# A change to a kernel

A Trainium2 kernel in Tile for eight cores. Each change is traced through the code before it is run; then its result is given, and at the end why.

## The inputs

From the reference program:

~~~python
kernel_name = 'mk_adaln_attn_ffn_d1_seqx_r4_553b1d'
~~~

The reference program's inputs, by name, type and shape, before any split over the cores:

~~~text
x: bfloat16 [8, 512, 256]
cond_1024: bfloat16 [8, 256]
L0_cond_Wx: bfloat16 [256, 256]
L0_cond_Wh: bfloat16 [256, 256]
L0_cond_b: bfloat16 [256]
L0_attn_A_log: bfloat16 [64]
L0_attn_D: bfloat16 [256]
L0_attn_C_re: bfloat16 [256, 64]
L0_attn_C_im: bfloat16 [256, 64]
L0_attn_log_dt: bfloat16 [256]
L0_cond2_W_f: bfloat16 [256, 256]
L0_cond2_b_f: bfloat16 [256]
L0_cond2_W_i: bfloat16 [256, 256]
L0_cond2_b_i: bfloat16 [256]
L0_cond2_W_h: bfloat16 [256, 256]
L0_cond2_b_h: bfloat16 [256]
L0_ffn_router_w: bfloat16 [256, 16]
L0_ffn_router_b: bfloat16 [16]
L0_ffn_w_gate: bfloat16 [16, 256, 352]
L0_ffn_w_up: bfloat16 [16, 256, 352]
L0_ffn_w_down: bfloat16 [16, 352, 256]
L0_ffn_sw_gate: bfloat16 [256, 352]
L0_ffn_sw_up: bfloat16 [256, 352]
L0_ffn_sw_down: bfloat16 [352, 256]
~~~

## The kernel

This version passes the check below.

~~~python
import ml_dtypes
import numpy as np
import concourse.bass as bass
import concourse.tile as tile
from concourse import mybir
from concourse.kernels.custom_comms.mesh import tile_mesh_allgather_device
from concourse.replica_groups import get_cc_xor_peer_info
F32, F16, BF = mybir.dt.float32, mybir.dt.float16, mybir.dt.bfloat16
U32, U16, I32 = mybir.dt.uint32, mybir.dt.uint16, mybir.dt.int32
AF = mybir.ActivationFunctionType
OP = mybir.AluOpType
AX = mybir.AxisListType
SYNC = mybir.DependencyInfo(mybir.DependencyClass.Sync, mybir.DependencyReason.DATA)
NOSYNC = mybir.DependencyInfo(mybir.DependencyClass.NoSync, mybir.DependencyReason.SCHED_ONLY)
GROUPS = [list(range(8))]
ALL = ("core_a", "core_b", "hbm")
WARM = 18
NSEG = 64
E = 16
NT = 23
CAP = 640.0
TOL = 2.0 ** -8
NFIX = 16
LATE = 3
OOB = 2000.0
def input_shard_spec():
    return {
        "x": (ALL, None, None),
        "cond_1024": (ALL, None),
        "L0_attn_C_re": (ALL, None),
        "L0_attn_log_dt": (ALL,),
    }
def _tables():
    p = np.arange(128)
    base = 8 * (p % 64) + p // 64
    kk = np.arange(512)
    fwd = np.zeros((128, 4, 1024), np.float16)
    for g in range(4):
        t = base + 2 * g
        ang = np.pi * ((t[:, None] * (2 * kk[None, :] + 1)) % 2048) / 1024.0
        fwd[:, g, :512] = np.cos(ang)
        fwd[:, g, 512:] = np.sin(ang)
    l = np.arange(512)
    inv = np.zeros((128, 8, 512), np.float16)
    for q in range(4):
        k = 128 * q + p
        ang = np.pi * ((l[None, :] * (2 * k[:, None] + 1)) % 2048) / 1024.0
        inv[:, q, :] = np.cos(ang)
        inv[:, 4 + q, :] = np.sin(ang)
    return fwd, inv, base.astype(np.float32)
def kernel(tc, ins, outs):
    nc = tc.nc
    V, S, P, G, D = nc.vector, nc.scalar, nc.tensor, nc.gpsimd, nc.sync
    fwd_np, inv_np, base_np = _tables()
    fwd_d = nc.inline_tensor(fwd_np, name="dft_fwd")
    inv_d = nc.inline_tensor(inv_np, name="dft_inv")
    eyeb_d = nc.inline_tensor(np.eye(128).astype(ml_dtypes.bfloat16), name="eye_b")
    c_tri, c_base, c_row, c_iota, c_thr, c_tau, c_dst, c_g2, c_p = 0, 128, 256, 384, 400, 404, 428, 432, 440
    cst_np = np.zeros((128, 441), np.float32)
    cst_np[:, c_tri:c_tri + 128] = np.triu(np.ones((128, 128)), 1)
    cst_np[:, c_base:c_base + 128] = base_np
    cst_np[:, c_row:c_row + 128] = np.arange(128)
    cst_np[:, c_iota:c_iota + E] = np.arange(E)
    cst_np[:, c_thr:c_thr + 4] = 128 * np.arange(4)
    cst_np[:, c_tau:c_tau + NT] = np.arange(NT)
    cst_np[:, c_dst:c_dst + 4] = 8 * np.arange(128)[:, None] + 2 * np.arange(4)[None, :] + 1 - OOB
    cst_np[:, c_g2:c_g2 + 8] = (np.arange(2)[:, None] + 2 * np.arange(4)[None, :]).reshape(8)
    cst_np[:, c_p] = np.arange(128)
    cst_d = nc.inline_tensor(cst_np, name="consts")
    lower = (np.arange(8)[None, :] < np.arange(8)[:, None]).astype(np.float32)
    mask_d = nc.inline_tensor(np.tile(lower, (1, 128)), name="lowmask")
    xin, out = ins["x"], outs[0]
    pid = nc.sync.partition_id()
    with tc.sbuf_pool(name="sb", bufs=1) as sb, tc.sbuf_pool(name="wk", bufs=2) as wk, \
            tc.psum_pool(name="ps", bufs=1) as ps:
        turns = []
        def pt(tag, shape=(128, 512), dt=F32, name=None):
            if tag == "u":
                tag = "bk"[len(turns) % 2]
                turns.append(tag)
            return ps.tile(list(shape), dt, tag=tag, bufs=2, name=name or "ps_" + tag)
        x_t = sb.tile([128, 4, 256], BF, name="x_t")
        D.dma_start(out=x_t[:], in_=xin[0].rearrange("(i p) d -> p i d", p=128))
        eyeb = sb.tile([128, 128], BF, name="eyeb")
        S.dma_start(out=eyeb[:], in_=eyeb_d[:, :])
        Wx = sb.tile([128, 2, 256], BF, name="Wx")
        D.dma_start(out=Wx[:], in_=ins["L0_cond_Wx"].rearrange("(k p) h -> p k h", p=128))
        Wh = sb.tile([128, 2, 256], BF, name="Wh")
        S.dma_start(out=Wh[:], in_=ins["L0_cond_Wh"].rearrange("(k p) h -> p k h", p=128))
        brow = sb.tile([128, 256], BF, name="brow")
        G.memset(brow[:], 0.0)
        row0 = sb.tile([2, 128], BF, name="row0")
        D.dma_start(out=row0[:], in_=ins["cond_1024"][0].rearrange("(k p) -> k p", p=128))
        G.dma_start(out=brow[0:1, :], in_=ins["L0_cond_b"].rearrange("(o d) -> o d", o=1))
        dtb = sb.tile([128, 16], BF, name="dtb")
        alb = sb.tile([128, 1], BF, name="alb")
        for h in range(2):
            D.dma_start(out=alb[64 * h:64 * h + 64, :], in_=ins["L0_attn_A_log"].rearrange("(n o) -> n o", o=1))
            D.dma_start(out=dtb[64 * h:64 * h + 64, :],
                        in_=ins["L0_attn_log_dt"][16 * h:16 * h + 16].rearrange("(o m) -> o m", o=1).to_broadcast([64, 16]))
        rows = sb.tile([8, 128], BF, name="rows")
        for i, n in enumerate(["L0_attn_D", "L0_cond2_b_f", "L0_cond2_b_i", "L0_cond2_b_h"]):
            G.dma_start(out=rows[2 * i:2 * i + 2, :], in_=ins[n].rearrange("(k p) -> k p", p=128))
        cst = sb.tile([128, 441], F32, name="cst")
        D.dma_start(out=cst[:], in_=cst_d[:, :])
        C16 = sb.tile([16, 2, 64], BF, name="C16")
        G.dma_start(out=C16[:], in_=ins["L0_attn_C_re"].rearrange("(h m) n -> m h n", h=2))
        fwd = sb.tile([128, 4, 1024], F16, name="fwd", tag="fwd")
        D.dma_start(out=fwd[:], in_=fwd_d[:, :, :])
        gw_n = {}
        for n in ("W_f", "W_i", "W_h"):
            gw_n[n] = sb.tile([128, 2, 256], BF, name="n" + n)
            D.dma_start(out=gw_n[n][:], in_=ins["L0_cond2_" + n].rearrange("(k p) d -> p k d", p=128))
        inv = sb.tile([128, 8, 512], F16, name="inv", tag="inv")
        D.dma_start(out=inv[:], in_=inv_d[:, :, :])
        lmask = sb.tile([128, 8], F32, name="lmask")
        D.dma_start(out=lmask[:], in_=mask_d[bass.ds(pid, 1), :].rearrange("o (p r) -> (o p) r", p=128))
        rw = sb.tile([128, 2, E], BF, name="rw")
        D.dma_start(out=rw[:], in_=ins["L0_ffn_router_w"].rearrange("(k p) e -> p k e", p=128))
        rbp = sb.tile([128, E], BF, name="rbp")
        G.memset(rbp[:], 0.0)
        D.dma_start(out=rbp[0:1, :], in_=ins["L0_ffn_router_b"].rearrange("(o e) -> o e", o=1))
        wg = sb.tile([128, E + 1, 2, 352], BF, name="wg")
        wu = sb.tile([128, E + 1, 2, 352], BF, name="wu")
        wd = sb.tile([128, E + 1, 3, 256], BF, name="wd")
        G.memset(wd[96:128, :, 2, :], 0.0)
        for (t, n) in ((wg, "gate"), (wu, "up")):
            D.dma_start(out=t[:, E, :, :], in_=ins["L0_ffn_sw_" + n].rearrange("(k p) f -> p k f", p=128))
        D.dma_start(out=wd[:, E, 0:2, :], in_=ins["L0_ffn_sw_down"][0:256].rearrange("(k p) f -> p k f", p=128))
        D.dma_start(out=wd[0:96, E, 2, :], in_=ins["L0_ffn_sw_down"][256:352])
        for e in range(E):
            D.dma_start(out=wg[:, e, :, :], in_=ins["L0_ffn_w_gate"][e].rearrange("(k p) f -> p k f", p=128))
            D.dma_start(out=wu[:, e, :, :], in_=ins["L0_ffn_w_up"][e].rearrange("(k p) f -> p k f", p=128))
            D.dma_start(out=wd[:, e, 0:2, :], in_=ins["L0_ffn_w_down"][e, 0:256].rearrange("(k p) f -> p k f", p=128))
            if e % 4 == 3:
                D.dma_start(out=wd[0:96, e - 3:e + 1, 2, :], in_=ins["L0_ffn_w_down"][e - 3:e + 1, 256:352].rearrange("e p f -> p e f"))
        ones_s = sb.tile([128, 128], BF, name="ones_s")
        V.memset(ones_s[:], 1.0)
        ones4 = sb.tile([128, 256], BF, name="ones4")
        V.memset(ones4[:], 1.0)
        zero = sb.tile([128, 512], F32, name="zero")
        G.memset(zero[:], 0.0)
        rw32 = sb.tile([128, 2, E], F32, name="rw32")
        G.tensor_copy(out=rw32[:], in_=rw[:])
        epsb = sb.tile([128, 1], F32, name="epsb")
        V.memset(epsb[:], 1e-8)
        xP = sb.tile([128, 2, 8, NSEG + 3], BF, name="xP")
        V.memset(xP[:, :, :, 0:3], 0.0)
        xT = xP[:, :, :, 3:]
        for h in range(2):
            px = pt("a", (128, 512), BF, "px")
            for i in range(4):
                P.transpose(px[:, 128 * i:128 * i + 128], x_t[:, i, 128 * h:128 * h + 128], eyeb[:])
            dst, src = xT[:, h].rearrange("p s k -> p k s"), px[:].rearrange("p (k s) -> p k s", s=8)
            if h:
                S.activation(out=dst, in_=src, func=AF.Copy)
            else:
                V.tensor_copy(out=dst, in_=src)
        h0v = sb.tile([128, 2], F32, name="h0v")
        vec = sb.tile([128, 8], F32, name="vec")
        Dv, bfv, biv, bhv = (vec[:, 2 * i:2 * i + 2] for i in range(4))
        eyeh = sb.tile([128, 128], F16, name="eyeh")
        V.tensor_copy(out=eyeh[:], in_=eyeb[:])
        hA = [sb.tile([128, 2, 2, 32], F16, name=f"hs{i}") for i in range(2)]
        uT = sb.tile([128, 2, 8, NSEG], F16, name="uT")
        latest = {}
        def seq(engine, inst):
            if engine in latest:
                tc.add_manual_dep(inst.ins, latest[engine].ins.name, NOSYNC, reason="in the order written")
            latest[engine] = inst
            return inst
        def mm(*args, **kw):
            return seq("PE", P.matmul(*args, skip_group_check=True, **kw))
        def turn_pe(*args):
            return seq("PE", P.transpose(*args))
        def act(**kw):
            return seq("ACT", S.activation(**kw))
        u4 = sb.tile([128, 4, 256], F16, name="u4")
        todo = []
        def fft_turn(U, g):
            pu = pt("a", (128, 256), F16, "pu")
            for h in range(2):
                turn_pe(pu[:, 128 * h:128 * h + 128],
                        uT[:, h, 2 * g:2 * g + 2, :].rearrange("p s k -> p (s k)"), eyeh[:])
            V.tensor_copy(out=u4[:, g, :], in_=pu[:])
            todo.extend((U, g, q) for q in (0, 4, 1, 5, 2, 6, 3, 7))
        def fft_queue(n):
            for U, g, q in todo[:n]:
                mm(U[q % 4][:, q // 4, :], lhsT=fwd[:, g, 128 * q:128 * q + 128], rhs=u4[:, g, :],
                   start=(g == 0 and q < 4), stop=(g == 3))
            del todo[:n]
        trib = sb.tile([128, 128], BF, name="trib")
        V.tensor_copy(out=trib[:], in_=cst[:, c_tri:c_tri + 128])
        i128 = sb.tile([128, 128], BF, name="i128")
        V.tensor_copy(out=i128[:], in_=cst[:, c_row:c_row + 128])
        alpha = sb.tile([128, 1], F32, name="alpha")
        dts = sb.tile([128, 16], F32, name="dts")
        nad = sb.tile([128, 16], F32, name="nad")
        arg2 = sb.tile([128, 16, 2, 4], F32, name="arg2")
        E2r = sb.tile([128, 16, 2, 4], F32, name="E2r")
        E2 = sb.tile([128, 16, 2, 2, 4], F16, name="E2")
        V.memset(E2[:], 0.0)
        E1 = sb.tile([128, 16, 2, 64], F16, name="E1", tag="e4")
        Kt = sb.tile([128, 4, 32], F16, name="Kt")
        Kmy = sb.tile([128, 256], F16, name="Kmy")
        Kall = sb.tile([128, 8, 256], F16, name="Kall")
        gwT = {}
        diagD = sb.tile([128, 2, 128], BF, name="diagD")
        def k_scales():
            pv = pt("k", (128, 8), BF, "pv")
            turn_pe(pv[:], rows[:], eyeb[0:8, 0:8])
            V.tensor_copy(out=vec[:], in_=pv[:])
            pc = pt("k", (128, 16), BF, "pc")
            turn_pe(pc[:], C16[:].rearrange("m h n -> m (h n)"), eyeb[0:16, 0:16])
            act(out=alpha[:], in_=alb[:], func=AF.Exp)
            act(out=dts[:], in_=dtb[:], func=AF.Exp)
            V.tensor_scalar(out=nad[:], in0=dts[:], scalar1=alpha[:], scalar2=-1.0, op0=OP.mult, op1=OP.mult)
            V.tensor_tensor(out=arg2[:].rearrange("p m s g -> p m (s g)"), in0=nad[:].unsqueeze(2).to_broadcast([128, 16, 8]),
                            in1=cst[:, c_g2:c_g2 + 8].unsqueeze(1).to_broadcast([128, 16, 8]), op=OP.mult)
            return pc
        def k_phases(pc):
            act(out=E2r[:], in_=arg2[:], func=AF.Exp)
            for h in range(2):
                half = slice(64 * h, 64 * h + 64)
                V.tensor_tensor(out=E2[half, :, h].rearrange("p m s g -> p m (s g)"), in0=E2r[half].rearrange("p m s g -> p m (s g)"),
                                in1=pc[half].unsqueeze(2).to_broadcast([64, 16, 8]), op=OP.mult)
        def k_rates(c):
            arg1 = wk.tile([128, 2, 64], F32, name="arg1", bufs=3)
            V.tensor_tensor(out=arg1[:], in0=nad[:, 2 * c:2 * c + 2].unsqueeze(2).to_broadcast([128, 2, 64]),
                            in1=cst[:, c_base:c_base + 64].unsqueeze(1).to_broadcast([128, 2, 64]), op=OP.mult)
            act(out=E1[:, 2 * c:2 * c + 2, 0, :], in_=arg1[:], func=AF.Exp)
            V.tensor_copy(out=E1[:, 2 * c:2 * c + 2, 1, :], in_=E1[:, 2 * c:2 * c + 2, 0, :])
        kps = {}
        def k_times(part):
            if part == 0:
                kps["pk"] = pt("k", (128, 16, 2, 2, 4), F32, "pk")
            pk = kps["pk"]
            for m in range(4 * part, 4 * part + 4):
                mm(pk[:, m].rearrange("p h s g -> p (h s g)"), lhsT=E1[:, m].rearrange("p s k -> p (s k)"),
                   rhs=E2[:, m].rearrange("p h s g -> p (h s g)"), start=(m == 0), stop=(m == 15))
            if part == 3:
                for s2 in range(2):
                    half = slice(64 * s2, 64 * s2 + 64)
                    for h in range(2):
                        V.tensor_copy(out=Kt[half, :, 16 * h:16 * h + 16].rearrange("p g m -> p m g"), in_=pk[half, :, h, s2, :])
        def k_spectrum(part):
            if part == 0:
                kps["pkf"] = pt("k", (128, 8, 32), F32, "pkf")
            pkf = kps["pkf"]
            for q in (part,):
                for g in range(4):
                    mm(pkf[:, q, :], lhsT=fwd[:, g, 128 * q:128 * q + 128], rhs=Kt[:, g, :],
                       start=(q == 0 and g == 0), stop=(g == 3))
            if part == 7:
                V.tensor_scalar(out=Kmy[:], in0=pkf[:].rearrange("p q m -> p (q m)"), scalar1=1.0 / 512.0, scalar2=None, op0=OP.mult)
                tile_mesh_allgather_device(tc, Kall[:], Kmy[:], "R p f -> S p R f", replica_groups=GROUPS)
        def gate_weights(n):
            gwT[n] = sb.tile([128, 2, 256], BF, name="T" + n)
            pw = pt("a", (128, 2, 256), BF, "pw")
            for k in range(2):
                for h in range(2):
                    turn_pe(pw[:, k, 128 * h:128 * h + 128], gw_n[n][:, h, 128 * k:128 * k + 128], eyeb[:])
            V.tensor_copy(out=gwT[n][:], in_=pw[:])
        xw = [pt("t", (128, 8, 2, 32), F32, f"xw{i}") for i in range(2)]
        def x_part(i, part):
            m, k = part // 3, part % 3
            if k < 2:
                mm(xw[i][:, :, m, :], lhsT=Wx[:, k, 128 * m:128 * m + 128], rhs=xT[:, k, :, 32 * i:32 * i + 32],
                   start=(part == 0), stop=False)
            else:
                mm(xw[i][:, :, m, :], lhsT=brow[:, 128 * m:128 * m + 128], rhs=ones4[:].rearrange("p (s k) -> p s k", k=32),
                   start=False, stop=False)
        between = {2 * j: [] for j in range(WARM + 9)}
        between.update({2 * j + 1: [] for j in range(WARM + 9)})
        def at(j, i, f, *args):
            between[2 * j + i].append(lambda: f(*args))
        def scales():
            kps["pc"] = k_scales()
        at(2, 1, scales)
        at(4, 0, lambda: k_phases(kps["pc"]))
        for c in range(8):
            at(4 + (c + 1) // 2, (c + 1) % 2, k_rates, c)
        for c in range(6):
            at(11 + c, 1, x_part, 0, c)
            at(4 + c, 1, x_part, 1, c)
        for c in range(4):
            at(8 + c, 0, k_times, c)
        for c in range(8):
            at(12 + c, 0, k_spectrum, c)
        U = []
        def start_fft():
            U.extend(pt("u", (128, 2, 256), F32, f"U{i}") for i in range(4))
        at(WARM + 2, 1, start_fft)
        at(WARM, 0, gate_weights, "W_f")
        at(WARM, 1, gate_weights, "W_i")
        at(WARM + 1, 0, gate_weights, "W_h")
        for g in range(4):
            at(WARM + 2 * g + 2, 1, fft_turn, U, g)
            if g < 3:
                for b in range(4):
                    at(WARM + 2 * g + 3 + b // 2, b % 2, fft_queue, 2)
        def fill(i, j, m):
            if m == 0:
                pr[i, j // 2] = pt("ab"[i], (128, 2, 2, 32), F32, "pr")
            o = pr[i, j // 2][:, :, m, :]
            c = 3 + (j - WARM) // 8 + 32 * i
            s = (j - WARM) % 8
            for k in range(2):
                mm(o, lhsT=Wx[:, k, 128 * m:128 * m + 128], rhs=xP[:, k, s:s + 2, c:c + 32], start=(m == 0 and k == 0), stop=False)
            mm(o, lhsT=brow[:, 128 * m:128 * m + 128], rhs=ones_s[:, 0:64].rearrange("p (s k) -> p s k", s=2), start=False, stop=False)
        guess = sb.tile([128, 2, NSEG], F16, name="guess")
        prev = None
        pr = {}
        for i in range(2):
            for m in range(2):
                fill(i, 0, m)
        for j in range(WARM + 8):
            a = max(0, -(-(WARM - j) // 8))
            d = j - WARM
            nxt = hA[(j + 1) % 2]
            if j == WARM:
                G.tensor_copy(out=guess[:].rearrange("p m (h k) -> p h m k", h=2), in_=prev[:])
            for i in range(2):
                c0 = a if i == 0 else 0
                pre = pr[i, j // 2][:, j % 2] if j < WARM else xw[i][:, d]
                if prev is not None:
                    for k in range(2):
                        for m in range(2):
                            mm(pre[:, m, c0:], lhsT=Wh[:, k, 128 * m:128 * m + 128], rhs=prev[:, i, k, c0:],
                               start=False, stop=(k == 1))
                act(out=nxt[:, i, :, c0:], in_=pre[:, :, c0:], func=AF.Tanh)
                if j >= WARM:
                    V.tensor_copy(out=uT[:, :, d, 32 * i:32 * i + 32], in_=nxt[:, i])
                if j // 2 * 2 + 2 < WARM:
                    fill(i, j // 2 * 2 + 2, j % 2)
                if i == 1 and j == 0:
                    ph = pt("t", (128, 2), BF, "ph")
                    turn_pe(ph[:], row0[:], eyeb[0:2, 0:2])
                    V.tensor_copy(out=h0v[:], in_=ph[:])
                    for t in hA:
                        V.tensor_copy(out=t[:, 0, :, 0:3], in_=h0v[:].unsqueeze(2).to_broadcast([128, 2, 3]))
                for f in between[2 * j + i]:
                    f()
            prev = nxt
        for f in between[2 * (WARM + 8)] + between[2 * (WARM + 8) + 1]:
            f()
        fft_queue(32)
        for h in range(2):
            V.tensor_scalar(out=diagD[:, h, :], in0=eyeb[:], scalar1=Dv[:, h:h + 1], scalar2=None, op0=OP.mult)
        gap = sb.tile([128, 2, NSEG - 1], F32, name="gap")
        G.tensor_tensor(out=gap[:], in0=guess[:, :, 1:NSEG], in1=uT[:, :, 7, 0:NSEG - 1], op=OP.subtract)
        G.tensor_tensor(out=gap[:], in0=gap[:], in1=gap[:], op=OP.mult)
        worst = sb.tile([128, 1], F32, name="worst")
        V.reduce_max(out=worst[:], in_=gap[:].rearrange("p m k -> p (m k)"), axis=AX.X)
        bad = sb.tile([128, 1], BF, name="bad")
        V.tensor_scalar(out=bad[:], in0=worst[:], scalar1=TOL * TOL, scalar2=None, op0=OP.is_gt)
        pbad = pt("t", (1, 1), F32, "pbad")
        P.matmul(pbad[:], lhsT=bad[:], rhs=ones_s[:, 0:1], start=True, stop=True)
        nbad = sb.tile([1, 1], I32, name="nbad")
        V.tensor_copy(out=nbad[:], in_=pbad[:])
        apart = nc.values_load(nbad[:], min_val=0, max_val=128,
                               skip_runtime_bounds_check_because="a count of at most 128 partitions")
        Us = sb.tile([128, 4, 2, 256], F16, name="Us", tag="e4")
        Y = sb.tile([128, 2, 4, 256], F16, name="Y", tag="Y")
        x1 = sb.tile([128, 2, 512], F16, name="x1")
        dummy = sb.tile([1, 4], F32, name="dummy")
        def conv(U, preload):
            if preload:
                S.activation(out=dummy[:, 0:1], in_=uT[0:1, 0, 7, 63:64], func=AF.Sigmoid)
            x1p = [pt("a", (128, 512), F32, "x1p") for h in range(2)]
            for h in range(2):
                P.matmul(x1p[h][:], lhsT=eyeb[:], rhs=xT[:, h].rearrange("p s k -> p k s"), start=True, stop=False)
                P.matmul(x1p[h][:], lhsT=diagD[:, h, :], rhs=uT[:, h].rearrange("p s k -> p k s"), start=False, stop=False)
            for i in range(4):
                S.activation(out=Us[:, i], in_=U[i][:], func=AF.Copy)
                uu = Us[:, i].rearrange("p c (r m) -> p c r m", m=32)
                kc, ks = (Kall[:, :, 32 * q:32 * q + 32].unsqueeze(1).to_broadcast([128, 2, 8, 32]) for q in (i, 4 + i))
                tA = wk.tile([128, 2, 256], F16, name="tA")
                tB = wk.tile([128, 2, 256], F16, name="tB")
                V.tensor_tensor(out=tA[:].rearrange("p c (r m) -> p c r m", m=32), in0=uu, in1=kc, op=OP.mult)
                (G if i % 2 == 1 else V).tensor_tensor(out=tB[:].rearrange("p c (r m) -> p c r m", m=32), in0=uu, in1=ks, op=OP.mult)
                V.tensor_tensor(out=Y[:, 0, i], in0=tA[:, 0], in1=tB[:, 1], op=OP.subtract)
                V.tensor_tensor(out=Y[:, 1, i], in0=tB[:, 0], in1=tA[:, 1], op=OP.add)
            if preload:
                scrap = pt("t", (128, 512), F32, "scrap")
                for i in range(3):
                    P.matmul(scrap[:], lhsT=eyeh[:], rhs=Us[:, i].rearrange("p c m -> p (c m)"), start=True, stop=True)
            for i in range(4):
                for c in range(2):
                    for h in range(2):
                        P.matmul(x1p[h][:], lhsT=Y[:, c, i, 128 * h:128 * h + 128], rhs=inv[:, 4 * c + i, :],
                                 start=False, stop=(i == 3 and c == 1))
            S.activation(out=x1[:, 0], in_=x1p[0][:], func=AF.Copy)
            V.tensor_copy(out=x1[:, 1], in_=x1p[1][:])
        conv(U, True)
        with tc.If(apart > 0):
            hc = sb.tile([128, 2], F16, name="hc")
            V.tensor_copy(out=hc[:], in_=h0v[:])
            with tc.For_i(0, NSEG) as kk:
                for s in range(8):
                    pr1 = pt("a", (128, 2), F32, "pr1")
                    for m in range(2):
                        cols = slice(128 * m, 128 * m + 128)
                        for k in range(2):
                            P.matmul(pr1[:, m:m + 1], lhsT=Wx[:, k, cols], rhs=xT[:, k, s, bass.ds(kk, 1)],
                                     start=(m == 0 and k == 0), stop=False, skip_group_check=True)
                        P.matmul(pr1[:, m:m + 1], lhsT=brow[:, cols], rhs=ones_s[:, 0:1], start=False, stop=False,
                                 skip_group_check=True)
                        for k in range(2):
                            P.matmul(pr1[:, m:m + 1], lhsT=Wh[:, k, cols], rhs=hc[:, k:k + 1], start=False, stop=(k == 1),
                                     skip_group_check=True)
                    S.activation(out=hc[:], in_=pr1[:], func=AF.Tanh)
                    V.tensor_copy(out=uT[:, :, s, bass.ds(kk, 1)], in_=hc[:].unsqueeze(2))
            U = [pt("u", (128, 2, 256), F32, f"V{i}") for i in range(4)]
            for g in range(4):
                fft_turn(U, g)
            fft_queue(32)
            conv(U, False)
        hT = sb.tile([128, 2, 512], F32, name="hT", tag="Y")
        hi = sb.tile([128, 2, 512], F16, name="hi")
        gt = sb.tile([128, 16, 512], F32, name="gt", tag="big")
        sf, si, gs, tc1, lnf, L, Gs, Q = ([gt[:, 2 * n + m, :] for m in range(2)] for n in range(8))
        Pn, r = si, Gs
        for m in range(2):
            pg = {}
            for n, tg in (("W_f", "u"), ("W_i", "u"), ("W_h", "t")):
                pg[n] = pt(tg, (128, 512), F32, "pg" + n)
                for k in range(2):
                    P.matmul(pg[n][:], lhsT=gwT[n][:, k, 128 * m:128 * m + 128], rhs=x1[:, k, :],
                             start=(k == 0), stop=(k == 1))
            S.activation(out=sf[m], in_=pg["W_f"][:], func=AF.Sigmoid, bias=bfv[:, m:m + 1])
            last_sig = S.activation(out=si[m], in_=pg["W_i"][:], func=AF.Sigmoid, bias=biv[:, m:m + 1])
            V.scalar_tensor_tensor(out=gs[m], in0=sf[m], scalar=epsb[:], in1=si[m], op0=OP.add, op1=OP.add)
            V.scalar_tensor_tensor(out=sf[m], in0=gs[m], scalar=epsb[:], in1=sf[m], op0=OP.mult, op1=OP.add)
            V.scalar_tensor_tensor(out=tc1[m], in0=pg["W_h"][:], scalar=bhv[:, m:m + 1], in1=si[m],
                                   op0=OP.add, op1=OP.mult)
        load_ln = S.preload_act_table_set("natural_log_exp_and_others")
        tc.add_manual_dep(load_ln.ins, last_sig.ins.name, NOSYNC, reason="one table switch")
        for m in range(2):
            ln = S.activation(out=gs[m], in_=gs[m], func=AF.Ln)
            tc.add_manual_dep(ln.ins, load_ln.ins.name, NOSYNC, reason="one table switch")
            ln = S.activation(out=lnf[m], in_=sf[m], func=AF.Ln)
            tc.add_manual_dep(ln.ins, load_ln.ins.name, NOSYNC, reason="one table switch")
            V.tensor_tensor_scan(out=L[m], data0=lnf[m], data1=gs[m], initial=0.0, op0=OP.add, op1=OP.subtract)
        for m in range(2):
            S.activation(out=r[m], in_=gs[m], func=AF.Exp, scale=-1.0)
            G.tensor_tensor(out=tc1[m], in0=tc1[m], in1=r[m], op=OP.mult)
            (G if m else V).tensor_tensor(out=sf[m], in0=sf[m], in1=r[m], op=OP.mult)
        for m in range(2):
            S.activation(out=Pn[m], in_=L[m], func=AF.Exp, scale=-1.0, bias=L[m][:, 511:512])
            S.activation(out=Q[m], in_=L[m], func=AF.Exp)
        for m in range(2):
            V.tensor_tensor_scan(out=Gs[m], data0=tc1[m], data1=sf[m], initial=0.0, op0=OP.add, op1=OP.mult)
            V.tensor_tensor(out=Gs[m], in0=Gs[m], in1=Pn[m], op=OP.mult)
            V.scalar_tensor_tensor(out=hT[:, m], in0=Q[m], scalar=h0v[:, m:m + 1], in1=Gs[m], op0=OP.mult, op1=OP.add)
            S.activation(out=hi[:, m], in_=hT[:, m], func=AF.Copy)
        pl = pt("t", (128, 4, E), F32, "pl")
        for i in range(4):
            P.matmul(pl[:, i, :], lhsT=ones_s[:], rhs=rbp[:], start=(i == 0), stop=False, skip_group_check=True)
        for k in range(2):
            for i in range(4):
                last_pl = P.matmul(pl[:, i, :], lhsT=hT[:, k, 128 * i:128 * i + 128], rhs=rw32[:, k, :],
                         start=False, stop=(k == 1), skip_group_check=True)
        htok = sb.tile([128, 4, 256], F16, name="htok")
        pht = pt("a", (128, 4, 256), F16, "pht")
        for k in range(2):
            for i in range(4):
                x = P.transpose(pht[:, i, 128 * k:128 * k + 128], hi[:, k, 128 * i:128 * i + 128], eyeh[:])
                tc.add_manual_dep(x.ins, last_pl.ins.name, NOSYNC, reason="router first")
        for i2 in range(2):
            S.activation(out=htok[:, 2 * i2:2 * i2 + 2, :], in_=pht[:, 2 * i2:2 * i2 + 2, :], func=AF.Copy)
        m8 = sb.tile([128, 4, 8], F32, name="m8")
        i8 = sb.tile([128, 4, 8], U32, name="i8")
        for i in range(4):
            V.max(out=m8[:, i, :], in_=pl[:, i, :])
        for i in range(4):
            V.max_index(out=i8[:, i, :], in_max=m8[:, i, :], in_values=pl[:, i, :])
        ix = sb.tile([128, 2, 4], F32, name="ix")
        V.tensor_copy(out=ix[:], in_=i8[:, :, 0:2].rearrange("p i k -> p k i"))
        iota = cst[:, c_iota:c_iota + E]
        oh = sb.tile([128, 2, 4, E], F32, name="oh")
        V.tensor_tensor(out=oh[:], in0=iota.unsqueeze(1).unsqueeze(1).to_broadcast([128, 2, 4, E]),
                        in1=ix[:].unsqueeze(3).to_broadcast([128, 2, 4, E]), op=OP.is_equal)
        Mb = sb.tile([128, 4, E], BF, name="Mb")
        V.tensor_tensor(out=Mb[:], in0=oh[:, 0], in1=oh[:, 1], op=OP.add)
        ptot = pt("a", (128, E), F32, "ptot")
        for i in range(4):
            P.matmul(ptot[:], lhsT=ones_s[:], rhs=Mb[:, i, :], start=(i == 0), stop=(i == 3))
        ppos = pt("t", (128, 4, E), F32, "ppos")
        P.matmul(ppos[:], lhsT=trib[:], rhs=Mb[:], start=True, stop=False, skip_group_check=True)
        for i in range(3):
            for i2 in range(i + 1, 4):
                last_pos = P.matmul(ppos[:, i2, :], lhsT=ones_s[:], rhs=Mb[:, i, :], start=False, stop=(i == 2), skip_group_check=True)
        gtm = sb.tile([128, E, 4], F32, name="gtm")
        V.tensor_tensor(out=gtm[:], in0=ptot[:].unsqueeze(2).to_broadcast([128, E, 4]),
                        in1=cst[:, c_thr:c_thr + 4].unsqueeze(1).to_broadcast([128, E, 4]), op=OP.is_gt)
        ntl = sb.tile([128, E], F32, name="ntl")
        V.reduce_sum(out=ntl[:], in_=gtm[:], axis=AX.X)
        tend = sb.tile([128, E], F32, name="tend")
        V.tensor_tensor_scan(out=tend[:], data0=ntl[:], data1=zero[:, 0:E], initial=0.0, op0=OP.add, op1=OP.add)
        gst = sb.tile([128, E], F32, name="gst")
        V.tensor_tensor(out=gst[:], in0=tend[:], in1=ntl[:], op=OP.subtract)
        gsl = sb.tile([128, 4, E], F32, name="gsl")
        V.scalar_tensor_tensor(out=gsl[:], in0=gst[:].unsqueeze(1).to_broadcast([128, 4, E]), scalar=128.0, in1=ppos[:],
                               op0=OP.mult, op1=OP.add)
        etm = sb.tile([128, E], F32, name="etm")
        V.tensor_scalar(out=etm[:], in0=tend[:], scalar1=cst[:, c_p:c_p + 1], scalar2=None, op0=OP.is_le)
        etc = sb.tile([128, 1], F32, name="etc")
        V.reduce_sum(out=etc[:], in_=etm[:], axis=AX.X)
        etb = sb.tile([128, 1], BF, name="etb")
        V.tensor_copy(out=etb[:], in_=etc[:])
        pet = pt("a", (1, 32), F32, "pet")
        P.matmul(pet[:], lhsT=etb[:], rhs=eyeb[:, 0:32], start=True, stop=True)
        slot = sb.tile([128, 2, 4], F32, name="slot")
        tmp = sb.tile([128, 2, 4, E], F32, name="slot_tmp")
        V.tensor_tensor(out=tmp[:], in0=oh[:], in1=gsl[:].unsqueeze(1).to_broadcast([128, 2, 4, E]), op=OP.mult)
        V.reduce_sum(out=slot[:], in_=tmp[:], axis=AX.X)
        eti = sb.tile([1, NT], I32, name="eti")
        V.tensor_copy(out=eti[:], in_=pet[:, 0:NT])
        firsts = {}
        def tile_slots(t0, t1):
            n = t1 - t0
            tau = cst[:, c_tau + t0:c_tau + t1]
            aa = sb.tile([128, 2, n, 4], F32, name=f"aa{t0}")
            for k in range(2):
                V.scalar_tensor_tensor(out=aa[:, k], in0=tau.unsqueeze(2).to_broadcast([128, n, 4]), scalar=-128.0,
                                       in1=slot[:, k].unsqueeze(1).to_broadcast([128, n, 4]), op0=OP.mult, op1=OP.add)
            V.scalar_tensor_tensor(out=aa[:], in0=aa[:], scalar=-128.0, in1=aa[:], op0=OP.mult, op1=OP.max)
            last = V.tensor_tensor(out=stau[:, t0:t1], in0=aa[:, 0], in1=aa[:, 1], op=OP.min)
            in0t = sb.tile([128, n, 4], F32, name=f"in0t{t0}")
            V.tensor_tensor(out=in0t[:], in0=aa[:, 0], in1=aa[:, 1], op=OP.is_lt)
            firsts[t0] = in0t
            V.tensor_tensor(out=rdst[:, t0:t1], in0=cst[:, c_dst:c_dst + 4].unsqueeze(1).to_broadcast([128, n, 4]), in1=in0t[:],
                            op=OP.subtract)
            return last
        stau = sb.tile([128, NT, 4], BF, name="stau")
        rdst = sb.tile([128, NT, 4], F16, name="rdst")
        routed = tile_slots(0, NFIX)
        def load_experts(t0, t1):
            _, regs = nc.values_load_multi_w_load_instructions(
                eti[0:1, t0:t1], engines=[mybir.EngineType.PE], min_val=0, max_val=E,
                skip_runtime_bounds_check_because="a count of at most 16 thresholds")
            return list(regs)
        ev = dict(zip(range(NFIX), load_experts(0, NFIX)))
        ET = mybir.EngineType
        def tile_exists(t):
            return nc.values_load(eti[0:1, t:t + 1], engines=[ET.PE, ET.Activation, ET.DVE, ET.Pool], min_val=0, max_val=E,
                                  skip_runtime_bounds_check_because="a count of at most 16 thresholds") < E
        more = tile_exists(NFIX)
        cnt = sb.tile([128, E], F32, name="cnt")
        x = V.tensor_copy(out=cnt[:], in_=ptot[:])
        tc.add_manual_dep(x.ins, routed.ins.name, NOSYNC, reason="routing first")
        call = sb.tile([128, 8, E], F32, name="call")
        tile_mesh_allgather_device(tc, call[:], cnt[:], "R p f -> S p R f", replica_groups=GROUPS)
        dl = sb.tile([128, 4, E], F32, name="dl")
        x = V.tensor_tensor(out=dl[:], in0=pl[:], in1=m8[:, :, 0:1].to_broadcast([128, 4, E]), op=OP.subtract)
        ex = sb.tile([128, 4, E], F32, name="ex")
        last_exp = S.activation(out=ex[:], in_=dl[:], func=AF.Exp)
        basep = sb.tile([128, 4, 256], F32, name="basep", tag="e4")
        acts = sb.tile([128, 3, 512], BF, name="acts")
        for f in range(3):
            w_f = min(128, 352 - 128 * f)
            pgt = pt("u", (128, 512), F32, "pgt")
            pup = pt("u", (128, 512), F32, "pup")
            for (pp_, w_) in ((pgt, wg), (pup, wu)):
                for k in range(2):
                    x = P.matmul(pp_[0:w_f, :], lhsT=w_[:, E, k, 128 * f:128 * f + w_f], rhs=hi[:, k, :], start=(k == 0), stop=(k == 1))
                    tc.add_manual_dep(x.ins, (last_pl if f < 1 else last_pos).ins.name, NOSYNC, reason="routing first")
            sg = wk.tile([128, 512], BF, name="sg", bufs=2)
            sl = S.activation(out=sg[0:w_f, :], in_=pgt[0:w_f, :], func=AF.Silu)
            tc.add_manual_dep(sl.ins, last_exp.ins.name, NOSYNC, reason="one table switch")
            su = wk.tile([128, 512], BF, name="su", bufs=2)
            S.activation(out=su[0:w_f, :], in_=pup[0:w_f, :], func=AF.Copy)
            G.tensor_tensor(out=acts[0:w_f, f, :], in0=su[0:w_f, :], in1=sg[0:w_f, :], op=OP.mult)
        comb = nc.dram_tensor("comb", [1024, 256], BF)
        for h in range(2):
            D.dma_start(out=comb[512 * h:512 * h + 512, :].rearrange("(p r) c -> p (r c)", p=128), in_=zero[:].bitcast(BF))
        acts5 = [sb.tile([128, 384], BF, name=f"act{i}") for i in range(5)]
        for t in acts5:
            G.memset(t[:, 352:384], 0.0)
        pidx = pt("t", (128, NT, 2), F32, "pidx")
        P.matmul(pidx[:].rearrange("p t c -> p (t c)"), lhsT=zero[:, 0:64].bitcast(BF), rhs=zero[:, 0:NT].bitcast(BF),
                 start=True, stop=False, skip_group_check=True)
        scat = []
        late = sb.tile([128, 4 + 6 * LATE, 128], F16, name="late", tag="fwd")
        toks = late[:, 0:4, :]
        for i in range(4):
            x = V.tensor_scalar(out=toks[:, i, :], in0=i128[:], scalar1=4.0, scalar2=float(i), op0=OP.mult, op1=OP.add)
            tc.add_manual_dep(x.ins, routed.ins.name, NOSYNC, reason="routing first")
        turned, late_y = {}, {}
        wsel = sb.tile([128, LATE, 4, 2], F16, name="wsel")
        def is_late(t):
            return NFIX - LATE <= t < NFIX
        def work(t, shape, dt, name, bufs):
            return wk.tile(shape, dt, name=name, bufs=bufs) if t < NFIX else wk.tile(shape, dt, name=name + "_over", bufs=1)
        def dispatch(t):
            Pm = work(t, [128, 4, 128], F16, "Pm", 3)
            V.tensor_tensor(out=Pm[:], in0=i128[:].unsqueeze(1).to_broadcast([128, 4, 128]),
                            in1=stau[:, t, :].unsqueeze(2).to_broadcast([128, 4, 128]), op=OP.is_equal)
            pxs = pt("a", (128, 2, 128), F32, "pxs")
            for k in range(2):
                for i in range(4):
                    P.matmul(pxs[:, k, :], lhsT=htok[:, i, 128 * k:128 * k + 128], rhs=Pm[:, i, :],
                             start=(k == 0 and i == 0), stop=(i == 3), skip_group_check=True)
            for i in range(4):
                n = 2 if is_late(t) else 1
                P.matmul(pidx[:, t, 0:n], lhsT=Pm[:, i, :], rhs=wsel[:, t - NFIX + LATE, i, :] if is_late(t) else rdst[:, t, i:i + 1],
                         start=False, stop=(i == 3), skip_group_check=True)
            Xs = work(t, [128, 2, 128], BF, "Xs", 3)
            S.activation(out=Xs[:], in_=pxs[:], func=AF.Copy)
            return Xs
        def upgate(t, Xs):
            pgt = pt("u", (128, 352), F32, "pgt")
            pup = pt("u", (128, 352), F32, "pup")
            for (pp_, w_) in ((pgt, wg), (pup, wu)):
                for k in range(2):
                    P.matmul(pp_[:], lhsT=Xs[:, k, :], rhs=w_[:, bass.ds(ev[t], 1), k, :].rearrange("p o f -> p (o f)"),
                             start=(k == 0), stop=(k == 1))
            sg = work(t, [128, 352], BF, "sgr", 3)
            S.activation(out=sg[:], in_=pgt[:], func=AF.Silu)
            act = acts5[t % 3] if t < NFIX else acts5[3 + t % 2]
            V.tensor_tensor(out=act[:, 0:352], in0=pup[:], in1=sg[:], op=OP.mult)
            return act,
        def turn(t, act):
            pat = pt("t", (128, 3, 128), BF, "pat")
            for f in range(3):
                P.transpose(pat[:, f, :], act[:, 128 * f:128 * f + 128], eyeb[:])
            actT = work(t, [128, 3, 128], BF, "actT", 3)
            V.tensor_copy(out=actT[:], in_=pat[:])
            if is_late(t):
                l0 = 4 + 6 * (t - NFIX + LATE)
                tok = wk.tile([128, 1], U32, name="tok", bufs=2)
                tokf = wk.tile([128, 1], F32, name="tokf", bufs=2)
                V.tensor_scalar(out=tok[:], in0=pidx[:, t, 0:1], scalar1=OOB, scalar2=None, op0=OP.add)
                V.tensor_scalar(out=tok[:], in0=tok[:], scalar1=1, scalar2=None, op0=OP.logical_shift_right)
                V.tensor_copy(out=tokf[:], in_=tok[:])
                turned[t] = late[:, l0:l0 + 4, :]
                V.tensor_scalar(out=turned[t], in0=toks, scalar1=tokf[:], scalar2=None, op0=OP.is_equal)
            return actT,
        def down(t, actT):
            py = pt("a", (128, 256), F32, "py")
            for f in range(3):
                P.matmul(py[:], lhsT=actT[:, f, :], rhs=wd[:, bass.ds(ev[t], 1), f, :].rearrange("p o f -> p (o f)"),
                         start=(f == 0), stop=(f == 2))
            if is_late(t):
                wsl = wk.tile([128, 1], F32, name="wsl", bufs=LATE)
                V.tensor_copy(out=wsl[:], in_=pidx[:, t, 1:2])
                l0 = 8 + 6 * (t - NFIX + LATE)
                late_y[t] = late[:, l0:l0 + 2, :].rearrange("p a c -> p (a c)")
                S.activation(out=late_y[t], in_=py[:], func=AF.Copy, scale=wsl[:])
                return
            dsti = work(t, [128, 1], U32, "dsti", 4)
            V.tensor_scalar(out=dsti[:], in0=pidx[:, t, 0:1], scalar1=OOB, scalar2=None, op0=OP.add)
            ysb = work(t, [128, 256], BF, "ysb", 4)
            S.activation(out=ysb[:], in_=py[:], func=AF.Copy)
            scat.append(G.indirect_dma_start(out=comb[:, :], out_offset=bass.IndirectOffsetOnAxis(ap=dsti[:], axis=0),
                                             in_=ysb[:], in_offset=None, bounds_check=1023, oob_is_err=False))
        def shared_down(i2):
            po = pt("u", (128, 2, 256), F32, "po")
            for ii in range(2):
                i = 2 * i2 + ii
                for k in range(2):
                    P.matmul(po[:, ii, 128 * k:128 * k + 128], lhsT=x1[:, k, 128 * i:128 * i + 128], rhs=eyeh[:],
                             start=(ii == 0 and k == 0), stop=False, skip_group_check=True)
                    P.matmul(po[:, ii, 128 * k:128 * k + 128], lhsT=hi[:, k, 128 * i:128 * i + 128], rhs=eyeh[:],
                             start=False, stop=False, skip_group_check=True)
                for f in range(3):
                    w_f = min(128, 352 - 128 * f)
                    P.matmul(po[:, ii, :], lhsT=acts[0:w_f, f, 128 * i:128 * i + 128], rhs=wd[0:w_f, E, f, :],
                             start=False, stop=(f == 2), skip_group_check=True)
            S.activation(out=basep[:, 2 * i2:2 * i2 + 2, :], in_=po[:], func=AF.Copy)
        def experts(t0, t1, i0, i1, st):
            for it in range(i0, i1):
                if t0 <= it - 3:
                    down(it - 3, *st.pop(it - 3))
                if t0 <= it - 2 < t1:
                    st[it - 2] = turn(it - 2, *st[it - 2])
                if t0 <= it - 1 < t1:
                    st[it - 1] = upgate(it - 1, st[it - 1])
                if it < t1:
                    st[it] = dispatch(it)
                if it in (1, 2):
                    shared_down(it - 1)
        st = {}
        experts(0, NFIX, 0, NFIX - LATE, st)
        Z = sb.tile([128, 4], F32, name="Z")
        zi = V.reduce_sum(out=Z[:], in_=ex[:], axis=AX.X)
        tc.add_manual_dep(zi.ins, routed.ins.name, NOSYNC, reason="routing first")
        t2e = sb.tile([128, 4, E], F32, name="t2e")
        zi = V.tensor_tensor(out=t2e[:], in0=ex[:], in1=oh[:, 1], op=OP.mult)
        tc.add_manual_dep(zi.ins, routed.ins.name, NOSYNC, reason="routing first")
        e2 = sb.tile([128, 4], F32, name="e2")
        V.reduce_sum(out=e2[:], in_=t2e[:], axis=AX.X)
        den = sb.tile([128, 4], F32, name="den")
        V.scalar_tensor_tensor(out=den[:], in0=Z[:], scalar=1e-9, in1=e2[:], op0=OP.mult, op1=OP.add)
        V.tensor_scalar(out=den[:], in0=den[:], scalar1=1.0, scalar2=None, op0=OP.add)
        v = sb.tile([128, 2, 4], F32, name="v")
        V.reciprocal(out=v[:, 0, :], in_=den[:])
        V.tensor_tensor(out=v[:, 1, :], in0=v[:, 0, :], in1=e2[:], op=OP.mult)
        offm = sb.tile([128, E, 8], F32, name="offm")
        V.tensor_tensor(out=offm[:], in0=call[:].rearrange("p r e -> p e r"),
                        in1=lmask[:].unsqueeze(1).to_broadcast([128, E, 8]), op=OP.mult)
        off = sb.tile([128, E], F32, name="off")
        V.reduce_sum(out=off[:], in_=offm[:], axis=AX.X)
        pos = sb.tile([128, 4, E], F32, name="pos")
        V.scalar_tensor_tensor(out=pos[:], in0=gst[:].unsqueeze(1).to_broadcast([128, 4, E]), scalar=-128.0, in1=gsl[:],
                               op0=OP.mult, op1=OP.add)
        V.tensor_tensor(out=pos[:], in0=pos[:], in1=off[:].unsqueeze(1).to_broadcast([128, 4, E]), op=OP.add)
        V.tensor_scalar(out=pos[:], in0=pos[:], scalar1=CAP, scalar2=None, op0=OP.is_lt)
        wt = sb.tile([128, 2, 4], F32, name="wt")
        V.tensor_tensor(out=tmp[:], in0=oh[:], in1=pos[:].unsqueeze(1).to_broadcast([128, 2, 4, E]), op=OP.mult)
        V.reduce_sum(out=wt[:], in_=tmp[:], axis=AX.X)
        V.tensor_tensor(out=wt[:], in0=wt[:], in1=v[:], op=OP.mult)
        dgw = sb.tile([128, 2, 4, 128], F16, name="dgw")
        for k in range(2):
            for i in range(4):
                V.tensor_scalar(out=dgw[:, k, i, :], in0=eyeh[:], scalar1=wt[:, k, i:i + 1], scalar2=None, op0=OP.mult)
        w01 = sb.tile([128, 4], F32, name="w01")
        V.tensor_tensor(out=w01[:], in0=wt[:, 0], in1=wt[:, 1], op=OP.subtract)
        wl = sb.tile([128, LATE, 4], F32, name="wl")
        V.tensor_tensor(out=wl[:], in0=firsts[0][:, NFIX - LATE:], in1=w01[:].unsqueeze(1).to_broadcast([128, LATE, 4]), op=OP.mult)
        V.tensor_copy(out=wsel[:, :, :, 0], in_=rdst[:, NFIX - LATE:NFIX, :])
        V.tensor_tensor(out=wsel[:, :, :, 1], in0=wl[:], in1=wt[:, 1].unsqueeze(1).to_broadcast([128, LATE, 4]), op=OP.add)
        def overflow(t):
            t1 = min(t + 2, NT)
            ev.update(zip(range(t, t1), load_experts(t, t1)))
            experts(t, t1, t, t1 + 3, {})
            if t1 < NT:
                with tc.If(tile_exists(t1)):
                    overflow(t1)
        with tc.If(more):
            tile_slots(NFIX, NT)
            overflow(NFIX)
        experts(0, NFIX, NFIX - LATE, NFIX, st)
        for a in range(len(scat)):
            for b in range(a):
                tc.declare_no_dep(scat[a].ins, scat[b].ins, reason="their rows are disjoint")
        crow = sb.tile([128, 8, 256], BF, name="crow", tag="inv")
        ld = D.dma_start(out=crow[:], in_=comb[:, :].rearrange("(p r) c -> p r c", p=128))
        for a in scat:
            tc.add_manual_dep(ld.ins, a.ins.name, SYNC, reason="rows scattered")
        experts(0, NFIX, NFIX, NFIX + 3, st)
        mine = sb.tile([128, 4, 256], BF, name="mine")
        last = NFIX - 1
        parts = [[(turned[t][:, i, :], late_y[t]) for t in range(NFIX - LATE, last)] for i in range(4)]
        rest = [[(dgw[:, k, i, :], crow[:, 2 * i + k, :]) for k in range(2)] + [(turned[last][:, i, :], late_y[last])] for i in range(4)]
        po = [pt("u", (128, 256), F32, "po") for i in range(4)]
        for i in range(4):
            for n, (w_, y_) in enumerate(parts[i]):
                P.matmul(po[i][:], lhsT=w_, rhs=y_, start=(n == 0), stop=False)
        for i in range(4):
            for n, (w_, y_) in enumerate(rest[i]):
                P.matmul(po[i][:], lhsT=w_, rhs=y_, start=False, stop=(n == 2))
            V.tensor_tensor(out=mine[:, i, :], in0=po[i][:], in1=basep[:, i, :], op=OP.add)
        every = sb.tile([128, 8, 4, 256], BF, name="every", tag="big")
        with tc.collective(replica_groups=GROUPS, shared_outs=[every[:]], sems=4) as cc:
            for arm in tc.SwitchCoreId([ET.Pool]):
                rank = arm.logical % 8
                def to_first(r):
                    return get_cc_xor_peer_info(arm.logical - rank + r, r, node_id_4=arm.node_id_4)
                peer = to_first(rank)
                for i in range(4):
                    cc.remote_dma(every[:, rank, i, :], mine[:, i, :], remote_sem=cc.sems[i],
                                  pid=peer.peer_pid, routing_id=peer.peer_routing_id, dma_engine_mask=peer.peer_dma_mask)
                if rank == 0:
                    for i in range(4):
                        cc.wait_inc(cc.sems[i], sum(to_first(r).peer_dma_mask.bit_count() for r in range(8)),
                                    acquire=[every[:, :, i, :]])
        with tc.If(pid == 0):
            for i in range(4):
                for h in range(2):
                    D.dma_start(out=out[4 * h:4 * h + 4, 128 * i:128 * i + 128].rearrange("r p c -> p r c"),
                                in_=every[:, 4 * h:4 * h + 4, i, :])
~~~

## The check

Each version is built for the chip and then run in the instruction-level simulator with its race detector on. The run must end, and the outputs must be finite and agree with the reference within bounds. A version can fail by a data race, a semaphore race, a deadlock, NaN or inf, wrong values, a read of memory that it has not written, or a refusal by the build. The simulator fills memory that was never written with NaN and refuses most reads of bytes that still belong to an earlier tile. Tile gives a tile its slot at its first write; tiles of one tag take their slots in the order in which the code first writes them, while other ready work may be reordered; a deadlock over slots is found when the kernel is built.

## Change 1, to the kernel above

~~~diff
--- before.py
+++ after.py
@@ -536,9 +536,9 @@
         stau = sb.tile([128, NT, 4], BF, name="stau")
         rdst = sb.tile([128, NT, 4], F16, name="rdst")
         routed = tile_slots(0, NFIX)
-        def load_experts(t0, t1):
+        def load_experts(t0, t1, at=None):
             _, regs = nc.values_load_multi_w_load_instructions(
-                eti[0:1, t0:t1], engines=[mybir.EngineType.PE], min_val=0, max_val=E,
+                eti[0:1, at or slice(t0, t1)], engines=[mybir.EngineType.PE], min_val=0, max_val=E,
                 skip_runtime_bounds_check_because="a count of at most 16 thresholds")
             return list(regs)
         ev = dict(zip(range(NFIX), load_experts(0, NFIX)))
@@ -593,10 +593,13 @@
             return NFIX - LATE <= t < NFIX
         def work(t, shape, dt, name, bufs):
             return wk.tile(shape, dt, name=name, bufs=bufs) if t < NFIX else wk.tile(shape, dt, name=name + "_over", bufs=1)
-        def dispatch(t):
+        rows = {}
+        def dispatch(t, tt=None):
+            at = slice(t, t + 1) if tt is None else bass.ds(tt, 1)
+            rows[t] = pidx[:, t, :] if tt is None else pt("t", (128, 2), F32, "pidx_over")[:]
             Pm = work(t, [128, 4, 128], F16, "Pm", 3)
             V.tensor_tensor(out=Pm[:], in0=i128[:].unsqueeze(1).to_broadcast([128, 4, 128]),
-                            in1=stau[:, t, :].unsqueeze(2).to_broadcast([128, 4, 128]), op=OP.is_equal)
+                            in1=stau[:, at, :].rearrange("p o i -> p (o i)").unsqueeze(2).to_broadcast([128, 4, 128]), op=OP.is_equal)
             pxs = pt("a", (128, 2, 128), F32, "pxs")
             for k in range(2):
                 for i in range(4):
@@ -604,8 +607,9 @@
                              start=(k == 0 and i == 0), stop=(i == 3), skip_group_check=True)
             for i in range(4):
                 n = 2 if is_late(t) else 1
-                P.matmul(pidx[:, t, 0:n], lhsT=Pm[:, i, :], rhs=wsel[:, t - NFIX + LATE, i, :] if is_late(t) else rdst[:, t, i:i + 1],
-                         start=False, stop=(i == 3), skip_group_check=True)
+                P.matmul(rows[t][:, 0:n], lhsT=Pm[:, i, :], rhs=wsel[:, t - NFIX + LATE, i, :] if is_late(t)
+                         else rdst[:, at, i:i + 1].rearrange("p o i -> p (o i)"),
+                         start=(tt is not None and i == 0), stop=(i == 3), skip_group_check=True)
             Xs = work(t, [128, 2, 128], BF, "Xs", 3)
             S.activation(out=Xs[:], in_=pxs[:], func=AF.Copy)
             return Xs
@@ -631,7 +635,7 @@
                 l0 = 4 + 6 * (t - NFIX + LATE)
                 tok = wk.tile([128, 1], U32, name="tok", bufs=2)
                 tokf = wk.tile([128, 1], F32, name="tokf", bufs=2)
-                V.tensor_scalar(out=tok[:], in0=pidx[:, t, 0:1], scalar1=OOB, scalar2=None, op0=OP.add)
+                V.tensor_scalar(out=tok[:], in0=rows[t][:, 0:1], scalar1=OOB, scalar2=None, op0=OP.add)
                 V.tensor_scalar(out=tok[:], in0=tok[:], scalar1=1, scalar2=None, op0=OP.logical_shift_right)
                 V.tensor_copy(out=tokf[:], in_=tok[:])
                 turned[t] = late[:, l0:l0 + 4, :]
@@ -644,13 +648,13 @@
                          start=(f == 0), stop=(f == 2))
             if is_late(t):
                 wsl = wk.tile([128, 1], F32, name="wsl", bufs=LATE)
-                V.tensor_copy(out=wsl[:], in_=pidx[:, t, 1:2])
+                V.tensor_copy(out=wsl[:], in_=rows[t][:, 1:2])
                 l0 = 8 + 6 * (t - NFIX + LATE)
                 late_y[t] = late[:, l0:l0 + 2, :].rearrange("p a c -> p (a c)")
                 S.activation(out=late_y[t], in_=py[:], func=AF.Copy, scale=wsl[:])
                 return
             dsti = work(t, [128, 1], U32, "dsti", 4)
-            V.tensor_scalar(out=dsti[:], in0=pidx[:, t, 0:1], scalar1=OOB, scalar2=None, op0=OP.add)
+            V.tensor_scalar(out=dsti[:], in0=rows[t][:, 0:1], scalar1=OOB, scalar2=None, op0=OP.add)
             ysb = work(t, [128, 256], BF, "ysb", 4)
             S.activation(out=ysb[:], in_=py[:], func=AF.Copy)
             scat.append(G.indirect_dma_start(out=comb[:, :], out_offset=bass.IndirectOffsetOnAxis(ap=dsti[:], axis=0),
@@ -721,16 +725,20 @@
         V.tensor_tensor(out=wl[:], in0=firsts[0][:, NFIX - LATE:], in1=w01[:].unsqueeze(1).to_broadcast([128, LATE, 4]), op=OP.mult)
         V.tensor_copy(out=wsel[:, :, :, 0], in_=rdst[:, NFIX - LATE:NFIX, :])
         V.tensor_tensor(out=wsel[:, :, :, 1], in0=wl[:], in1=wt[:, 1].unsqueeze(1).to_broadcast([128, LATE, 4]), op=OP.add)
-        def overflow(t):
-            t1 = min(t + 2, NT)
-            ev.update(zip(range(t, t1), load_experts(t, t1)))
-            experts(t, t1, t, t1 + 3, {})
-            if t1 < NT:
-                with tc.If(tile_exists(t1)):
-                    overflow(t1)
         with tc.If(more):
             tile_slots(NFIX, NT)
-            overflow(NFIX)
+            ev.update(zip([NFIX], load_experts(NFIX, NFIX + 1)))
+            experts(NFIX, NFIX + 1, NFIX, NFIX + 4, {})
+            ntiles = sb.tile([1, 1], I32, name="ntiles")
+            V.tensor_copy(out=ntiles[:], in_=tend[0:1, E - 1:E])
+            with tc.If(tile_exists(NFIX + 1)):
+                n = nc.values_load(ntiles[0:1, 0:1], min_val=NFIX + 2, max_val=NT,
+                                   skip_runtime_bounds_check_because="tiles of 1024 assignments to 16 experts")
+                with tc.For_i(NFIX + 1, n) as tt:
+                    t = NFIX + 1
+                    ev[t], = load_experts(tt, tt + 1, bass.ds(tt, 1))
+                    down(t, *turn(t, *upgate(t, dispatch(t, tt))))
+            pass
         experts(0, NFIX, NFIX - LATE, NFIX, st)
         for a in range(len(scat)):
             for b in range(a):
~~~

### Trace

1. The diff, in order.
 - `load_experts` gains `at`; the PE register load may use a runtime column of `eti`.
 - `rows = {}` rebinds a name. `dispatch(t, tt=None)` may index `stau` and `rdst` at runtime, and may put its index rows in a new PSUM tile `pidx_over`, tag "t".
 - The index matmul writes `rows[t]`, with `start` true only for a runtime tile at i = 0.
 - `turn` and `down` read `rows[t]` instead of `pidx[:, t, ...]`.
 - The recursive `overflow` goes. Tile 16 is done statically, `ntiles` [1,1] I32 is new, and a dynamic `For_i(17, n)` sits inside `tc.If(tile_exists(17))`, itself inside `tc.If(more)`.

2. Does rebinding `rows` break `k_scales`, which transposes `rows[:]`? The closure reads the name when called. `scales` is queued with `at(2, 1, scales)` and runs inside the recurrence loop, long before `rows = {}`. The parameter `at` likewise shadows the helper only inside `load_experts`, and the local `at` only inside `dispatch`. Both are harmless.

3. Are static tiles unchanged? For t = 0, `rows[0]` is `pidx[:, 0, :]`, the slice `0:1` flattens to the same [128,4], and `start` is `(False and ...)` = False. For t = 15, n = 2 and `rows[15][:, 0:2]` matches the old slice. The zeroing matmul on `pidx` still opens that bank, so tile 16 accumulates onto zero as before.

4. `experts(16, 17, 16, 20, {})` by hand: it = 16 dispatches 16; it = 17 runs upgate; it = 18 runs turn; it = 19 runs down. At it = 17 to 19 the test `it < t1` is false, and `16 <= it - 3` holds only at 19. One complete tile, no missing key.

5. Is the trip count right? `tend[:, 15]` is the total number of tiles. `eti[t]` counts experts with `tend <= t`, so `eti[17] < 16` means total > 17. With total 18 the loop makes one trip, tt = 17; with 20 it makes 17, 18, 19; with the maximum 23 the last is 22. The bounds 18 to 23 match. `ntiles` is written by V from `tend`, an exact small integer, before its load. `tile_slots(16, 23)` writes `stau` and `rdst` for every tt read.

6. Does the PSUM tag "t" run out? It has two slots. `pidx` holds one until the late tiles read it after the If. In a trip, `pidx_over` takes the other at its first matmul, and `pat` then wants a slot while `pidx_over` still has a reader, the `dsti` operation in `down`. That operation reads only `rows[17]`, fixed once the four index matmuls finish, and writes `dsti_over`. It does not depend on `pat`, `actT` or `py`. It is V work that can be scheduled ahead of the blocked transpose, so the slot frees. The pressure is real, but no cycle of dependences closes there.

7. PSUM bits of `pidx_over`: the first matmul has start at column 0, the other three accumulate on the same column, and only `[:, 0:1]` is read. The tile has its own bank, so `first_mm` clears nothing of `pidx`. The written column is the read one.

8. Operands: the moving operand `rdst[:, ds, i:i+1]` is a [128,1] F16 slice at an element-aligned runtime offset; `stau` is likewise an SBUF input of V. Partition stays in dim 0. `acts5[3 + 17 % 2]` is tile 4, whose columns 352:384 are zeroed. Weights use `ev[17]`, reloaded each trip by PE.

9. Scatter: each trip writes `comb` rows of one tile, disjoint from the rest. The default back edge drains and crosses all-engine barriers, so `dsti_over` and `ysb_over` are not overwritten under the DMA. The load of `crow` carries a SYNC edge to every member of `scat`, the looped one included.

10. Which engines enter the new loop? `tile_exists` loads its condition with `engines=[ET.PE, ET.Activation, ET.DVE, ET.Pool]`, SP left out. The removed body used just those four: matmuls, activations, V work and Pool scatters, with no D instruction. The other guarded blocks fit a condition living only on the engines that hold it: `pid` comes from `nc.sync.partition_id()` and guards only D copies, while `apart` is loaded with no engine list and guards the existing `For_i(0, NSEG)`.

11. Now `ntiles` is loaded with no engine list, as `apart` is, so on SP too, and `tc.For_i(NFIX + 1, n)` has the default back edge: drain, all-engine barrier, semaphore reset, second all-engine barrier. That needs five participants. Four hold the two guarding conditions and SP holds neither. On a core with at most 17 tiles, four engines skip the block, while SP has no register to decide by; SP entering the load and the loop would meet a barrier nobody else joins. If SP instead skips always, a core with 18 or more tiles has four engines waiting at the barrier. No line inside the If gives SP the condition. Whether the builder rejects an SP instruction under such an If is not printed.

12. Weighing: values, slots, PSUM bits and scatter order hold. The riskiest place is the all-engine loop beneath a condition loaded on four engines. The forecast is that SP and the other engines disagree about entering it, giving a hang, with a build refusal as the near alternative; a pass remains possible if the loop confines itself to the engines of its guard.

Verdict before the run: it deadlocks (chance of passing: 40 in 100).

### Result

The version deadlocked.

~~~text
concourse.bass_interp.DeadlockException: Deadlock detected!
Tile pidx_over_2069 (needed by I-2046, BassTileConditionalBlock from kernel.py::734) is waiting for a slot of tag 't' of pool 'ps' (bufs=2); only 1 of that tag's slots is held (by pidx_1399), but this control-flow block can't start until as many are free as its body uses.
If the tiles on a line above must be live at the same time, raise bufs= for their tag or give some of them another tag.
Core 0, ins I-5013, BassTileRelease from test.py::544 deadlocked waiting for instruction I-2052, InstTensorLoad from kernel.py::735 to complete in instruction I-5013
Core 0, ins I-5013, BassTileRelease from test.py::544 deadlocked waiting for instruction I-2049, InstTensorLoad from kernel.py::735 to complete in instruction I-5013
Core 0 deadlocked waiting for tile slot pidx_over_2069 (space=PSUM, bytes=262144, tag=Some("t_ps_103")) in instruction I-2046
~~~

## Trying a fix

The message says that `pidx_over_2069`, needed by the conditional block I-2046 at line 734, waits for tag 't', of which `pidx_1399` holds one of two slots. The change added `pt("t", (128, 2), F32, "pidx_over")`. Inside the block, `pidx_over` takes a slot and `turn` takes another for `pat`, so the body uses two. `pidx` stays live because late tiles 13 to 15 write and read it after the block, so only one slot can be free. Step 6 lets work inside the body free a slot, but the block needs both before it starts. The two loads at line 735 lie inside it, so release I-5013 waits too. One repair is to bring the body down to one 't' slot. Tag 'k' suits: the looped body uses it once, for one of `pgt` and `pup`, whereas 'a' already serves both `pxs` and `py`.

~~~diff
--- before.py
+++ after.py
@@ -597,5 +597,5 @@
         def dispatch(t, tt=None):
             at = slice(t, t + 1) if tt is None else bass.ds(tt, 1)
-            rows[t] = pidx[:, t, :] if tt is None else pt("t", (128, 2), F32, "pidx_over")[:]
+            rows[t] = pidx[:, t, :] if tt is None else pt("k", (128, 2), F32, "pidx_over")[:]
             Pm = work(t, [128, 4, 128], F16, "Pm", 3)
             V.tensor_tensor(out=Pm[:], in0=i128[:].unsqueeze(1).to_broadcast([128, 4, 128]),
~~~

The body then uses one 't' slot, for `pat`, beside the held `pidx`, and two 'k' slots, for `pidx_over` and one of `pgt` and `pup`. No 'k' tile has to survive across the block, so both can be free at its start, and PSUM stays at eight banks. The remaining risk is the one in step 11: the loop bound is loaded on every engine under conditions loaded on four, which this slot deadlock may have hidden. Chance of passing: 62 in 100.

The patched version was refused by the build.

~~~text
ValueError: tc.If if_I-2046: instruction I-6256 in arm block tile_context_88_test_kernel_if_I-1983_true_if_I-2046_false executes on engine SP, but the condition value is only available on Activation, DVE, PE, Pool — engines without the condition value skip the If's arms entirely, so this work would never execute and anything synchronizing with it would deadlock at the join. Make the condition value available on SP (e.g. values_load(..., engines=...) or alloc_registers(..., engines=...) that include it), or move this work out of the If.
~~~

### A second try, on top of the first

The first fault is gone: no slot of tag 't' is named any more, and the fault it hid now shows. In `if_I-2046`, inside the arm of `if_I-1983`, I-6256 executes on SP while the condition exists only on Activation, DVE, PE and Pool. `tile_exists` loads it with exactly that list. The change put there `nc.values_load(ntiles...)` with no engine list and a `tc.For_i` whose default back edge is an all-engine barrier; what I-6256 itself does is not printed. Step 11 saw this disagreement. Restricting the load of `n` would leave the barrier without SP. With the loop left inside both Ifs, the repair must give SP both conditions, since an engine without the outer one skips the inner too. Dropping the list in `tile_exists` does this for `more` and the nested test alike, in the form `apart` uses for its own guarded loop.

~~~diff
--- before.py
+++ after.py
@@ -545,5 +545,5 @@
         ET = mybir.EngineType
         def tile_exists(t):
-            return nc.values_load(eti[0:1, t:t + 1], engines=[ET.PE, ET.Activation, ET.DVE, ET.Pool], min_val=0, max_val=E,
+            return nc.values_load(eti[0:1, t:t + 1], min_val=0, max_val=E,
                                   skip_runtime_bounds_check_because="a count of at most 16 thresholds") < E
         more = tile_exists(NFIX)
~~~

Every engine now holds both conditions, so SP enters or skips the block with the other four and the barriers of `For_i` have all five participants. `apart > 0` already guards such a loop in the passing kernel. SP gains two registers and waits for `eti`, on which no earlier copy depends. What remains is the SYNC edge from the looped scatter to the load of `crow`, and the runtime slices, neither yet seen through a complete run. Chance of passing: 74 in 100.

The patched version passed the check.

The run confirms the two edits together; it was not run on a chip. The second hunk was not run alone. The patch cures both faults. It gives up a free "k" slot for `pgt` or `pup` while `pidx_over` is live, and SP now takes part in both Ifs. Tag "b" has the same room. What I-6256 itself does stays open, and try 2's "would leave the barrier without SP" is untested.

## Why change 1 failed

The slot rule comes from the first message: a control-flow block "can't start until as many are free as its body uses". In the passing base the `overflow` body took only `pat` tiles from "t", since its index rows lay in `pidx` itself.

The second message gives the other rule: an engine without the condition value skips the If's arms entirely, so nothing in an arm may execute on it. The base body had matmuls, activations, V work and Pool scatters, and no all-engine loop, so four engines were enough.

On a chip. The build stops while the instructions are being ordered, so no program exists and nothing reaches a chip.

The trace in hindsight. The outcome was right, but the fault that decided it was another one. Step 11 decided it with SP's missing condition; the first run stopped earlier, at a slot wait found while ordering. Step 11's fault was real and lay behind that: once the slots sufficed, the build refused SP's work, the alternative that step 12 named. The hang itself was never run.

Step 6 is false at "no cycle of dependences closes there" and at "so the slot frees". It had the right parts: two slots, one held by `pidx` past the If, and both `pidx_over` and `pat` in the body. It then let slots turn over inside a body that had not yet been allowed to start. Step 12 repeats this with "slots" among what holds.

To carry over. When a change adds a tile of a tag inside a Tile If or loop, count the tiles of that tag the body uses, at most `bufs`, and compare with `bufs` minus the slots held by tiles that the body does not use and that are still used after the block. Then check that each engine with work in the body, the loop's own included, holds the condition of every If around it.
